# A change to a kernel

A Trainium2 kernel in raw Bass for eight cores. Each change is traced through the code before it is run; then its result is given, and at the end why.

## The inputs

From the reference program:

~~~python
kernel_name = 'mk_dlrm_tower_d1_rec_r8_9e8cac'
~~~

The reference program's inputs, by name, type and shape, before any split over the cores:

~~~text
dense_ctx: float32 [2048, 16]
ids: int32 [2048, 40]
tbl_0: float32 [12500, 32]
tbl_1: float32 [125000, 32]
tbl_2: float32 [12500, 32]
tbl_3: float32 [1250, 32]
tbl_4: float32 [125000, 32]
tbl_5: float32 [1250, 32]
tbl_6: float32 [1000, 32]
tbl_7: float32 [1250, 32]
tbl_8: float32 [1000, 32]
tbl_9: float32 [1250, 32]
tbl_10: float32 [1000, 32]
tbl_11: float32 [1000, 32]
tbl_12: float32 [1000, 32]
tbl_13: float32 [125000, 32]
tbl_14: float32 [125000, 32]
tbl_15: float32 [1000, 32]
tbl_16: float32 [12500, 32]
tbl_17: float32 [12500, 32]
tbl_18: float32 [1250, 32]
tbl_19: float32 [1000, 32]
tbl_20: float32 [12500, 32]
tbl_21: float32 [1000, 32]
tbl_22: float32 [1000, 32]
tbl_23: float32 [1000, 32]
tbl_24: float32 [125000, 32]
tbl_25: float32 [1000, 32]
tbl_26: float32 [12500, 32]
tbl_27: float32 [12500, 32]
tbl_28: float32 [125000, 32]
tbl_29: float32 [12500, 32]
tbl_30: float32 [12500, 32]
tbl_31: float32 [1000, 32]
tbl_32: float32 [1250, 32]
tbl_33: float32 [1000, 32]
tbl_34: float32 [12500, 32]
tbl_35: float32 [12500, 32]
tbl_36: float32 [1000, 32]
tbl_37: float32 [1000, 32]
tbl_38: float32 [12500, 32]
tbl_39: float32 [1000, 32]
W_top1: float32 [32, 512]
b_top1: float32 [512]
W_top2: float32 [512, 256]
b_top2: float32 [256]
W_top3: float32 [256, 1]
L0_rec_W: float32 [780, 32, 32]
L0_rec_dense_w: float32 [780, 16]
L0_rec_dense_b: float32 [16]
L0_rec_gamma: float32 [16]
L0_rec_beta: float32 [16]
~~~

## The kernel

This version passes the check below.

~~~python
from contextlib import ExitStack
import concourse.bass as bass
from concourse import mybir
F32 = mybir.dt.float32
F32R = mybir.dt.float32r
I32 = mybir.dt.int32
U16 = mybir.dt.uint16
ALU = mybir.AluOpType
ACT = mybir.ActivationFunctionType
CORES = 8
P = 128
BATCH = 2048
NB = BATCH // CORES
BT = NB // P
FIELDS = 40
E = 32
D = 16
LN_EPS = 0.001
HID1, HID2 = 512, 256
M1, M2 = HID1 // P, HID2 // P
CF = P // E
CHUNKS = FIELDS // CF
BATCHES = [(J, Is) for J in range(CHUNKS) for Is in [(I, I + 1) if I < J else (I,) for I in range(0, J + 1, 2)]]
OPS = [(J, [(r, I) for r in rs for I in Is if CF * I + r < CF * J + CF - 1]) for J, Is in BATCHES for rs in ((0, 1), (2, 3))]
NO, N_BATCH = len(OPS), len(BATCHES)
FIRST_BATCH = [min(b for b in range(N_BATCH) if BATCHES[b][0] == J) for J in range(CHUNKS)]
UNIT0 = [sum(len(us) for _, us in OPS[:o]) for o in range(NO)]
NU = sum(len(us) for _, us in OPS)
W_BLOCK0 = [J * (J + 1) // 2 for J in range(CHUNKS + 1)]
T_RING, PROD_RING, RED_LAG = 3, 6, 2
def tile_of(o, n):
    return (n + len(OPS[o - 1][1]) * (o % 2)) % CF
TILE_UNITS = [[UNIT0[o] + n for o in range(NO) for n in range(len(OPS[o][1])) if tile_of(o, n) == tile]
              for tile in range(CF)]
HOT_FIELDS = [6, 8, 10, 11, 12, 15, 19, 21, 22, 23, 25, 31, 33, 36, 37, 39, 3, 5, 7, 9]
GATHER_FIELDS = [f for f in range(FIELDS) if f not in HOT_FIELDS]
HOT_CHUNKS = (0, 1, 3, 4, 6)
GATHER_CHUNKS = (2, 5, 7, 8, 9)
HOT_K = {0: 8, 1: 8, 3: 8, 4: 8, 6: 10}
ONES = [(J, k) for J in HOT_CHUNKS for k in range(HOT_K[J])]
ONES_RING = 14
DVE_BEFORE = {
    (0, 0): 0, (0, 1): 0, (0, 2): 0, (0, 3): 0, (0, 4): 0, (0, 5): 0,
    (1, 0): 0, (1, 1): 0, (1, 2): 0, (1, 4): 2, (1, 5): 2, (1, 6): 2,
    (3, 0): 4, (3, 2): 4, (3, 4): 4, (3, 6): 6,
    (4, 0): 7, (4, 2): 8, (4, 3): 9, (4, 5): 10, (4, 6): 10,
    (6, 0): 16, (6, 2): 18, (6, 4): 19, (6, 6): 20, (6, 8): 21,
}
ACT_ONES = [q for q, block in enumerate(ONES) if block not in DVE_BEFORE]
ROW_BLOCKS = max(HOT_K.values())
_FIELDS_OF = {J: (HOT_FIELDS[CF * HOT_CHUNKS.index(J):] if J in HOT_CHUNKS else GATHER_FIELDS[CF * GATHER_CHUNKS.index(J):])[:CF]
              for J in range(CHUNKS)}
ORDER = [f for J in range(CHUNKS) for f in _FIELDS_OF[J]]
TBL0 = {J: sum(CF * HOT_K[i] for i in HOT_CHUNKS if i < J) for J in HOT_CHUNKS}
TBL_BLOCKS = sum(CF * HOT_K[i] for i in HOT_CHUNKS)
W_CHUNKS = [0, 3, 5, 7, 8, CHUNKS]
W_PARTS = [(W_BLOCK0[a], W_BLOCK0[b]) for a, b in zip(W_CHUNKS, W_CHUNKS[1:])]
DW_CHUNKS = [0, 4, 6, 8, CHUNKS]
DW_PARTS = [(UNIT0[2 * FIRST_BATCH[a]], UNIT0[2 * FIRST_BATCH[b]] if b < CHUNKS else NU)
            for a, b in zip(DW_CHUNKS, DW_CHUNKS[1:])]
LOADS = [
    ('idx', 0), ('ids', 0), ('table', 0), ('ids', 1), ('w', 0), ('table', 1), ('dw', 0), ('ids', 3), ('table', 3),
    ('ident', 0), ('w', 1), ('gathered', 2), ('ids', 4), ('table', 4), ('dw', 1), ('ids', 6), ('w', 2), ('table', 6),
    ('gathered', 5), ('dw', 2), ('w', 3), ('gathered', 7), ('w', 4), ('dw', 3), ('const', 0),
]
_COPY_AFTER = [2, 4, 6, 8, 11, 13, 16, 16, 16, 16]
ACT_STEPS = [step for n in range(len(ACT_ONES) + 1)
             for step in [('copy', J) for J in range(CHUNKS) if _COPY_AFTER[J] == n] + [('ones', q) for q in ACT_ONES[n:n + 1]]]
PIECES = {b: [] for b in range(-1, N_BATCH)}
PIECES[-1] = [('pick', ONES.index((0, k))) for k in range(HOT_K[0])]
for _J in range(1, CHUNKS):
    _first, _count = FIRST_BATCH[_J - 1], FIRST_BATCH[_J] - FIRST_BATCH[_J - 1]
    if _J in GATHER_CHUNKS:
        PIECES[FIRST_BATCH[_J] - 1].append(('rows', _J))
    else:
        for _k in range(HOT_K[_J]):
            PIECES[_first + _k * _count // HOT_K[_J]].append(('pick', ONES.index((_J, _k))))
PACE = 640
WARM_START, WARM_STATS, WARM_NORM = 22, 4, 3
def dlrm_tower(nc, dram, y_out):
    with ExitStack() as stack:
        def sb(name, shape, dt=F32):
            return stack.enter_context(nc.sbuf_tensor(name, shape, dt))
        def psum(name, shape):
            return stack.enter_context(nc.psum_tensor(name, shape, F32))
        def sem(name):
            return stack.enter_context(nc.semaphore(name))
        t_ps = psum("t_ps", [P, T_RING, 2, 2, NB])
        h_ps = psum("h_ps", [P, 512])
        plain_ps = psum("plain_ps", [P, 2, NB])
        w = sb("w", [P, W_BLOCK0[CHUNKS], P])
        dw = sb("dw", [P, NU * D])
        n_idx = len(GATHER_FIELDS) * BT
        idx = sb("idx", [P, n_idx + 2 * ROW_BLOCKS], I32)
        row_no = idx[:, n_idx:].bitcast(F32).rearrange("p (s k) -> p s k", s=2)
        x_rows = sb("x_rows", [P, len(GATHER_CHUNKS), BT, P])
        hot_ids = sb("hot_ids", [P, len(HOT_CHUNKS), CF * NB], U16)
        pace = sb("pace", [P, PACE], U16)
        hot_tbl = sb("hot_tbl", [P, TBL_BLOCKS, E])
        hot_ones = sb("hot_ones", [P, ONES_RING, CF, NB])
        one = sb("one", [P, 1])
        x_cols = sb("x_cols", [P, CHUNKS, NB])
        prod = sb("prod", [P, PROD_RING, CF, NB])
        ident = sb("ident", [P, P])
        warm = sb("warm", [P, NB], F32R)
        h_sb = sb("h_sb", [P, NB])
        sel_sb = sb("sel_sb", [P, D])
        sel_t = sb("sel_t", [D, P])
        centre = sb("centre", [D, P])
        sel_c = sb("sel_c", [P, P])
        stats = sb("stats", [P, BT, 6])
        mv = sb("mv", [P, BT, 2])
        eps = sb("eps", [P, 1])
        std = sb("std", [P, BT])
        inv = sb("inv", [P, BT])
        no_use, no_use2 = sb("no_use", [P, 1]), sb("no_use2", [P, 1])
        gamma_sb = sb("gamma_sb", [P, 1])
        cat_t = sb("cat_t", [P, NB])
        y_sb = sb("y_sb", [1, NB])
        b1_sb = sb("b1_sb", [P, M1])
        spare = hot_ones[:].rearrange("p q c b -> p (q c b)")
        a1 = spare[:, 0:M1 * NB].rearrange("p (m b) -> p m b", m=M1)
        a2 = spare[:, M1 * NB:(M1 + M2) * NB].rearrange("p (m b) -> p m b", m=M2)
        scaled, normed = [spare[:, (M1 + M2 + n) * NB:(M1 + M2 + n + 1) * NB] for n in (0, 1)]
        w2_sb = spare[:, 2048:2048 + M1 * HID2].rearrange("p (m h) -> p m h", m=M1)
        w1_sb = spare[:, 3072:3072 + P]
        b2_sb = sb("b2_sb", [P, M2])
        w3_sb = sb("w3_sb", [P, M2])
        s_ids = sem("s_ids")
        s_ident_in = sem("s_ident_in")
        s_dw = [sem(f"s_dw{n}") for n in range(len(DW_PARTS))]
        s_const = sem("s_const")
        s_hot_ids = {J: sem(f"s_hot_ids{J}") for J in HOT_CHUNKS}
        s_hot_tbl = {J: sem(f"s_hot_tbl{J}") for J in HOT_CHUNKS}
        s_ones_dve = sem("s_ones_dve")
        s_ones_act = sem("s_ones_act")
        s_far = sem("s_far")
        s_one = sem("s_one")
        s_pace = sem("s_pace")
        s_picked = sem("s_picked")
        s_w = [sem(f"s_w{n}") for n in range(len(W_PARTS))]
        s_x = {J: sem(f"s_x{J}") for J in GATHER_CHUNKS}
        s_warm = sem("s_warm")
        s_plain = sem("s_plain")
        s_cols = sem("s_cols")
        s_t = sem("s_t")
        s_prod = sem("s_prod")
        s_red = sem("s_red")
        s_ones = sem("s_ones")
        s_h = sem("s_h")
        s_z = sem("s_z")
        s_eps = sem("s_eps")
        s_stats = sem("s_stats")
        s_var = sem("s_var")
        s_inv = sem("s_inv")
        s_centre = sem("s_centre")
        s_sel_c = sem("s_sel_c")
        s_centred = sem("s_centred")
        s_scaled = sem("s_scaled")
        s_inv_cols = sem("s_inv_cols")
        s_normed = sem("s_normed")
        s_std = sem("s_std")
        s_h1 = sem("s_h1")
        s_a1_act = sem("s_a1_act")
        s_a1_dve = sem("s_a1_dve")
        s_h2 = sem("s_h2")
        s_a2_act = sem("s_a2_act")
        s_a2_dve = sem("s_a2_dve")
        s_yps = sem("s_yps")
        s_y = sem("s_y")
        s_out = sem("s_out")
        CONSTS = [(sel_sb[:], "sel"), (sel_t[:], "sel_t"), (centre[:], "centre"), (gamma_sb[:], "gamma"),
                  (cat_t[:], "ctx_in"), (w1_sb, "w1"), (b1_sb[:], "b1"), (w2_sb, "w2"),
                  (b2_sb[:], "b2"), (w3_sb[:], "w3")]
        N_CONST = len(CONSTS)
        GATHERED = 16 * BT * CF
        def slots_of(o):
            n = len(OPS[o][1])
            if len(BATCHES[o // 2][1]) == 1:
                return t_ps[:, o % T_RING, 0:n, 0, :]
            return t_ps[:, o % T_RING].rearrange("p n s b -> p (n s) b")[:, 0:n, :]
        t_banks = t_ps[:].rearrange("p o n s b -> p (o n) (s b)")
        z_ps = plain_ps[:, 0, 0:BT * D].rearrange("p (t d) -> p t d", d=D)
        sel_c_ps = plain_ps[:, 1, 0:P]
        centred_ps = t_banks[:, 0, 0:NB]
        inv_ps = t_banks[:, 1, 0:NB]
        h1_ps = [t_banks[:, 2 + m, 0:NB] for m in range(M1)]
        h2_ps = [[t_banks[:, 0, 0:P], t_banks[:, 1, 0:P]], [h_ps[:, 0:P], plain_ps[:, 0, 0:P]]]
        y_ps = [t_banks[0:1, 2, 0:P], t_banks[0:1, 3, 0:P]]
        block = stack.enter_context(nc.Block())
        def load(step, n):
            if step == 'ids':
                h = HOT_CHUNKS.index(n)
                nc.sync.dma_start(hot_ids[:, h, :],
                                  dram["hot_ids"][h:h + 1, :].to_broadcast([P, CF * NB])).then_inc(s_hot_ids[n], 16)
            elif step == 'gathered':
                nc.sync.wait_ge(s_x[n], GATHERED)
            elif step == 'ident':
                nc.sync.dma_start(ident[:, :], dram["ident"]).then_inc(s_ident_in, 16)
            elif step == 'idx':
                nc.sync.dma_start(idx[:, :], dram["ids_in"]).then_inc(s_ids, 16)
            elif step == 'table':
                b0, b1 = TBL0[n], TBL0[n] + CF * HOT_K[n]
                nc.sync.dma_start(hot_tbl[:, b0:b1, :].rearrange("p b e -> p (b e)"),
                                  dram["hot_tables"][:, b0 * E:b1 * E]).then_inc(s_hot_tbl[n], 16)
            elif step == 'w':
                g0, g1 = W_PARTS[n]
                nc.sync.dma_start(w[:, g0:g1, :].rearrange("p g c -> p (g c)"), dram["w"][:, g0 * P:g1 * P]).then_inc(s_w[n], 16)
            else:
                cols = slice(DW_PARTS[n][0] * D, DW_PARTS[n][1] * D)
                nc.sync.dma_start(dw[:, cols], dram["dw"][:, cols]).then_inc(s_dw[n], 16)
        @block.sync
        def _(sp):
            for step, n in LOADS:
                if step != 'const':
                    load(step, n)
                    continue
                sp.wait_ge(s_picked, len(ONES))
                for dst, src in CONSTS:
                    sp.dma_start(dst, dram[src]).then_inc(s_const, 16)
            sp.wait_ge(s_y, BT)
            sp.dma_start(y_out, y_sb[:, :]).then_inc(s_out, 16)
            sp.wait_ge(s_out, 16)
        @block.gpsimd
        def _(pool):
            pool.wait_ge(s_ids, 16)
            for n, J in enumerate(GATHER_CHUNKS):
                for t in range(BT):
                    for c in range(CF):
                        at = (n * BT + t) * CF + c
                        if at:
                            if at > 1:
                                pool.wait_ge(s_pace, at - 1)
                            nc.gpsimd.memset(pace[:, :], 1).then_inc(s_pace, 1)
                        pool.indirect_dma_start(
                            x_rows[:, n, t, E * c:E * c + E], None, dram[f"tbl_{ORDER[CF * J + c]}"],
                            bass.IndirectOffsetOnAxis(ap=idx[:, at:at + 1], axis=0),
                        ).then_inc(s_x[J], 16)
        @block.scalar
        def _(act):
            def copy_y(t):
                act.wait_ge(s_yps, t + 1)
                nc.scalar.activation(y_sb[:, t * P:t * P + P], y_ps[t], ACT.Copy).then_inc(s_y, 1)
            act.wait_ge(s_one, 1)
            nc.scalar.activation(no_use[:, :], one[:, :], ACT.Abs)
            act.wait_ge(s_ids, 16)
            made = 0
            for step, n in ACT_STEPS:
                if step == 'copy':
                    if n in GATHER_CHUNKS:
                        act.wait_ge(s_plain, sum(J in GATHER_CHUNKS for J in range(n + 1)))
                    else:
                        act.wait_ge(s_picked, ONES.index((n, HOT_K[n] - 1)) + 1)
                    nc.scalar.activation(x_cols[:, n, :], plain_ps[:, 0, :], ACT.Copy).then_inc(s_cols, 1)
                    continue
                J, k = ONES[n]
                if made == 0 or ONES[ACT_ONES[made - 1]][0] != J:
                    act.wait_ge(s_hot_ids[J], 16)
                if n >= ONES_RING:
                    act.wait_ge(s_picked, n + 1 - ONES_RING)
                block = hot_ones[:, n % ONES_RING].rearrange("p c b -> p (c b)")
                nc.scalar.activation(block, hot_ids[:, HOT_CHUNKS.index(J), :], ACT.Abs,
                                     bias=row_no[:, 1, k:k + 1]).then_inc(s_far, 1)
                made += 1
                act.wait_ge(s_far, made)
                nc.scalar.activation(block, block, ACT.Relu, bias=one[:, 0:1], scale=-1.0).then_inc(s_ones_act, 1)
            act.wait_ge(s_const, 16 * N_CONST)
            act.wait_ge(s_eps, 1)
            nc.scalar.activation(no_use2[:, :], eps[:, :], ACT.Sqrt)
            act.wait_ge(s_centre, 1)
            nc.scalar.activation(sel_c[:, :], sel_c_ps, ACT.Copy).then_inc(s_sel_c, 1)
            act.wait_ge(s_red, NO)
            nc.scalar.activation(h_sb[:, :], h_ps[:, 0:NB], ACT.Copy).then_inc(s_h, 1)
            act.wait_ge(s_var, 1)
            nc.scalar.activation(std[:, :], mv[:, :, 1], ACT.Sqrt, bias=eps[:, :]).then_inc(s_std, 1)
            for m in range(0, M1, 2):
                act.wait_ge(s_h1, m + 1)
                nc.scalar.activation(a1[:, m, :], h1_ps[m], ACT.Relu, bias=b1_sb[:, m:m + 1]).then_inc(s_a1_act, 1)
            for t in range(BT):
                act.wait_ge(s_h2, M2 * t + 1)
                nc.scalar.activation(a2[:, 0, t * P:t * P + P], h2_ps[t][0], ACT.Relu,
                                     bias=b2_sb[:, 0:1]).then_inc(s_a2_act, 1)
                if t:
                    copy_y(t - 1)
            copy_y(BT - 1)
        @block.vector
        def _(dve):
            nc.vector.memset(one[:, :], 1.0).then_inc(s_one, 1)
            nc.vector.memset(warm[:, :].bitcast(F32), 1.0).then_inc(s_warm, 1)
            nc.vector.memset(h_ps[:, 0:NB], 1.0).then_inc(s_ones, 1)
            nc.vector.memset(eps[:, :], LN_EPS).then_inc(s_eps, 1)
            def ones(q):
                J, k = ONES[q]
                if k == 0:
                    dve.wait_ge(s_hot_ids[J], 16)
                if q >= ONES_RING:
                    dve.wait_ge(s_picked, q + 1 - ONES_RING)
                nc.vector.tensor_scalar(hot_ones[:, q % ONES_RING].rearrange("p c b -> p (c b)"),
                                        hot_ids[:, HOT_CHUNKS.index(J), :], row_no[:, 0, k:k + 1], None,
                                        ALU.is_equal).then_inc(s_ones_dve, 1)
            dve.wait_ge(s_ids, 16)
            for o, (J, units) in enumerate(OPS):
                n = len(units)
                for block, before in DVE_BEFORE.items():
                    if before == o:
                        ones(ONES.index(block))
                if o == 2 * FIRST_BATCH[J]:
                    dve.wait_ge(s_cols, J + 1)
                dve.wait_ge(s_t, o + 1)
                if o >= PROD_RING:
                    dve.wait_ge(s_red, o + 1 - PROD_RING)
                xj = x_cols[:, J, :].rearrange("p (u b) -> p u b", u=1).to_broadcast([P, n, NB])
                nc.vector.tensor_tensor(prod[:, o % PROD_RING, 0:n, :], slots_of(o), xj, ALU.mult).then_inc(s_prod, 1)
            dve.wait_ge(s_z, 1)
            for t in range(BT):
                last = nc.vector.bn_stats(stats[:, t, :], z_ps[:, t, :])
            last.then_inc(s_stats, 1)
            dve.wait_ge(s_stats, 1)
            for t in range(BT):
                last = nc.vector.bn_aggr(mv[:, t, :], stats[:, t, :])
            last.then_inc(s_var, 1)
            dve.wait_ge(s_const, 16 * N_CONST)
            dve.wait_ge(s_centred, 1)
            nc.vector.tensor_scalar(scaled, centred_ps, gamma_sb[:, 0:1], None, ALU.mult).then_inc(s_scaled, 1)
            dve.wait_ge(s_std, 1)
            nc.vector.reciprocal(inv[:, :], std[:, :]).then_inc(s_inv, 1)
            dve.wait_ge(s_scaled, 1)
            dve.wait_ge(s_inv_cols, 1)
            nc.vector.tensor_tensor(normed, inv_ps, scaled, ALU.mult).then_inc(s_normed, 1)
            for m in range(1, M1, 2):
                dve.wait_ge(s_h1, m + 1)
                nc.vector.tensor_scalar(a1[:, m, :], h1_ps[m], b1_sb[:, m:m + 1], 0.0, ALU.add, ALU.max).then_inc(s_a1_dve, 1)
            for t in range(BT):
                dve.wait_ge(s_h2, M2 * t + 2)
                nc.vector.tensor_scalar(a2[:, 1, t * P:t * P + P], h2_ps[t][1], b2_sb[:, 1:2], 0.0, ALU.add,
                                        ALU.max).then_inc(s_a2_dve, 1)
        @block.tensor
        def _(pe):
            def keep_up(n, spare):
                for _ in range(n):
                    nc.tensor.matmul(spare, warm[:, 0:P], warm[:, :], start=True, stop=True)
            def pick(q):
                J, k = ONES[q]
                if k == 0:
                    pe.wait_ge(s_hot_tbl[J], 16)
                    if J:
                        pe.wait_ge(s_cols, J)
                if (J, k) in DVE_BEFORE:
                    pe.wait_ge(s_ones_dve, sum(block in DVE_BEFORE for block in ONES[:q + 1]))
                else:
                    pe.wait_ge(s_ones_act, ACT_ONES.index(q) + 1)
                for c in range(CF):
                    last = nc.tensor.matmul(plain_ps[E * c:E * c + E, 0, :], hot_tbl[:, TBL0[J] + c * HOT_K[J] + k, :],
                                            hot_ones[:, q % ONES_RING, c, :], start=(k == 0), stop=(k == HOT_K[J] - 1),
                                            tile_position=(0, E * c))
                last.then_inc(s_picked, 1)
            def rows(J):
                if J == GATHER_CHUNKS[0]:
                    pe.wait_ge(s_ident_in, 16)
                pe.wait_ge(s_cols, J)
                pe.wait_ge(s_x[J], GATHERED)
                for t in range(BT):
                    last = nc.tensor.transpose(plain_ps[:, 0, t * P:t * P + P], x_rows[:, GATHER_CHUNKS.index(J), t, :],
                                               ident[:, :])
                last.then_inc(s_plain, 1)
            def interact(b):
                J, Is = BATCHES[b]
                pair = (2 * b, 2 * b + 1)
                for n, (first, _) in enumerate(W_PARTS):
                    if b == FIRST_BATCH[J] and W_BLOCK0[J] == first:
                        pe.wait_ge(s_w[n], 16)
                if J in Is:
                    pe.wait_ge(s_cols, J + 1)
                for slot, I in enumerate(Is):
                    for o in pair:
                        if slot == 0 and o >= T_RING:
                            pe.wait_ge(s_prod, o + 1 - T_RING)
                        mine = [r for r, of in OPS[o][1] if of == I]
                        for r in mine:
                            rows = slice(E * r, E * r + E)
                            last = nc.tensor.matmul(t_ps[:, o % T_RING, r % 2, slot, :], w[rows, W_BLOCK0[J] + I, :],
                                                    x_cols[rows, I, :], start=True, stop=True, tile_position=(E * r, 0))
                        if slot == len(Is) - 1:
                            last.then_inc(s_t, 1)
            def reduce(o):
                pe.wait_ge(s_prod, o + 1)
                if o == 0:
                    pe.wait_ge(s_ones, 1)
                for part, (first, _) in enumerate(DW_PARTS):
                    if UNIT0[o] == first:
                        pe.wait_ge(s_dw[part], 16)
                for n in range(len(OPS[o][1])):
                    u, tile = UNIT0[o] + n, tile_of(o, n)
                    last = nc.tensor.matmul(h_ps[E * tile:E * tile + D, 0:NB], dw[:, u * D:u * D + D],
                                            prod[:, o % PROD_RING, n, :], start=(u == TILE_UNITS[tile][0]),
                                            stop=(u == TILE_UNITS[tile][-1]), tile_position=(0, E * tile))
                last.then_inc(s_red, 1)
            def pieces(b):
                for piece, n in PIECES[b]:
                    if piece == 'pick':
                        pick(n)
                    else:
                        rows(n)
            pe.wait_ge(s_warm, 1)
            keep_up(WARM_START, plain_ps[:, 1, :])
            for b in range(N_BATCH):
                if b == 0:
                    pieces(-1)
                interact(b)
                if b >= RED_LAG:
                    reduce(2 * (b - RED_LAG))
                    reduce(2 * (b - RED_LAG) + 1)
                pieces(b)
            pe.wait_ge(s_const, 16 * N_CONST)
            pe.wait_ge(s_cols, CHUNKS)
            nc.tensor.matmul(sel_c_ps, sel_t[:, :], centre[:, :], start=True, stop=True).then_inc(s_centre, 1)
            for o in range(2 * (N_BATCH - RED_LAG), NO):
                reduce(o)
            def output(t):
                for m in range(M2):
                    pe.wait_ge(s_a2_dve if m else s_a2_act, t + 1)
                    last = nc.tensor.matmul(y_ps[t], w3_sb[:, m:m + 1], a2[:, m, t * P:t * P + P],
                                            start=(m == 0), stop=(m == M2 - 1))
                last.then_inc(s_yps, 1)
            def first_layer(m, values, start):
                rows = slice(2 * D * m, 2 * D * m + 2 * D)
                return nc.tensor.matmul(h1_ps[m], w1_sb[rows, :], values[rows, :], start=start, stop=not start,
                                        tile_position=(2 * D * m, 0))
            for m in range(M1):
                first_layer(m, cat_t, True)
            pe.wait_ge(s_sel_c, 1)
            pe.wait_ge(s_h, 1)
            for t in range(BT):
                last = nc.tensor.matmul(z_ps[:, t, :], h_sb[:, t * P:t * P + P], sel_sb[:, :], start=True, stop=True)
            last.then_inc(s_z, 1)
            nc.tensor.matmul(centred_ps, sel_c[:, :], h_sb[:, :], start=True, stop=True).then_inc(s_centred, 1)
            keep_up(WARM_STATS, h_ps[:, NB:2 * NB])
            pe.wait_ge(s_inv, 1)
            for t in range(BT):
                last = nc.tensor.matmul(inv_ps[:, t * P:t * P + P], inv[:, t:t + 1].to_broadcast([P, P]), ident[:, :],
                                        start=True, stop=True)
            last.then_inc(s_inv_cols, 1)
            keep_up(WARM_NORM, h_ps[:, NB:2 * NB])
            pe.wait_ge(s_normed, 1)
            for m in range(M1):
                first_layer(m, normed, False).then_inc(s_h1, 1)
            for t in range(BT):
                rows = slice(t * P, t * P + P)
                for q in range(M1):
                    if t == 0:
                        pe.wait_ge(s_a1_dve if q % 2 else s_a1_act, q // 2 + 1)
                    for m in range(M2):
                        last = nc.tensor.matmul(h2_ps[t][m], w2_sb[:, q, m * P:m * P + P], a1[:, q, rows],
                                                start=(q == 0), stop=(q == M1 - 1))
                        if q == M1 - 1:
                            last.then_inc(s_h2, 1)
                if t:
                    output(t - 1)
            output(BT - 1)
def kernel(**inputs):
    import numpy as np
    from concourse.bass_utils import run_bass_kernel_spmd
    nc = bass.Bass("TRN2", target_bir_lowering=False)
    x = {n: np.ascontiguousarray(a) for n, a in inputs.items()}
    assert all(x[f"tbl_{f}"].shape[0] <= P * HOT_K[J] for J in HOT_CHUNKS for f in _FIELDS_OF[J])
    ids = x["ids"][:, ORDER].reshape(CORES, BT, P, CHUNKS, CF)
    low = np.ascontiguousarray(ids).view(np.uint16)[..., 0::2]
    low = low.reshape(CORES, BT, P, CHUNKS, CF)
    hot_ids = low[:, :, :, list(HOT_CHUNKS)].transpose(0, 3, 4, 1, 2).reshape(CORES, len(HOT_CHUNKS), CF * NB)
    ids = ids[:, :, :, list(GATHER_CHUNKS)].transpose(0, 2, 3, 1, 4).reshape(CORES, P, len(GATHER_FIELDS) * BT)
    beta = np.broadcast_to(x["L0_rec_beta"].reshape(D, 1), (CORES, D, NB))
    ctx = np.tile(np.concatenate([beta, x["dense_ctx"].reshape(CORES, NB, D).transpose(0, 2, 1)], axis=1), (1, M1, 1))
    pair = {}
    for i in range(FIELDS):
        for j in range(i + 1, FIELDS):
            pair[i, j] = len(pair)
    w = np.zeros((CF, E, W_BLOCK0[CHUNKS], CF, E), np.float32)
    dw_units = np.zeros((CF, NU, D), np.float32)
    for o, (J, units) in enumerate(OPS):
        for n, (r, I) in enumerate(units):
            for c in range(CF):
                if CF * I + r < CF * J + c:
                    a, b = ORDER[CF * I + r], ORDER[CF * J + c]
                    p = pair[min(a, b), max(a, b)]
                    w[r, :, W_BLOCK0[J] + I, c] = x["L0_rec_W"][p] if a < b else x["L0_rec_W"][p].T
                    dw_units[c, UNIT0[o] + n] = x["L0_rec_dense_w"][p]
    dw = np.repeat(dw_units.reshape(CF, NU * D), E, axis=0)
    hot_tables = np.zeros((TBL_BLOCKS, P, E), np.float32)
    for J in HOT_CHUNKS:
        for c, f in enumerate(_FIELDS_OF[J]):
            rows = np.zeros((HOT_K[J] * P, E), np.float32)
            rows[:x[f"tbl_{f}"].shape[0]] = x[f"tbl_{f}"]
            b0 = TBL0[J] + c * HOT_K[J]
            hot_tables[b0:b0 + HOT_K[J]] = rows.reshape(HOT_K[J], P, E)
    hot_tables = hot_tables.transpose(1, 0, 2).reshape(P, TBL_BLOCKS * E)
    row_no = np.arange(P * ROW_BLOCKS, dtype=np.float32).reshape(ROW_BLOCKS, P).T
    row_no = np.ascontiguousarray(np.concatenate([row_no, -row_no], axis=1))
    sel = np.zeros((P, D), np.float32)
    for r in range(CF):
        sel[E * r:E * r + D] = np.eye(D, dtype=np.float32)
    sel[D] = x["L0_rec_dense_b"]
    centre, gamma = np.zeros((D, P), np.float32), np.zeros((P, 1), np.float32)
    for m in range(M1):
        centre[:, 2 * D * m:2 * D * m + D] = np.eye(D) - 1 / D
        gamma[2 * D * m:2 * D * m + D, 0] = x["L0_rec_gamma"].reshape(D)
    shared = {
        **{f"tbl_{f}": x[f"tbl_{f}"] for f in GATHER_FIELDS}, "hot_tables": hot_tables,
        "w": w.reshape(P, -1), "dw": dw, "sel": sel, "sel_t": sel.T, "centre": centre,
        "gamma": gamma,
        "w1": x["W_top1"].reshape(2 * D, M1, P).transpose(1, 0, 2).reshape(P, P), "b1": x["b_top1"].reshape(M1, P).T,
        "w2": x["W_top2"].reshape(M1, P, HID2).transpose(1, 0, 2), "b2": x["b_top2"].reshape(M2, P).T,
        "w3": x["W_top3"].reshape(M2, P).T, "ident": np.eye(P, dtype=np.float32),
    }
    shared = {n: np.ascontiguousarray(a) for n, a in shared.items()}
    by_core = [{**shared, "ids_in": np.ascontiguousarray(np.concatenate([ids[c], row_no.view(np.int32)], axis=1)),
                "hot_ids": np.ascontiguousarray(hot_ids[c]), "ctx_in": np.ascontiguousarray(ctx[c])}
               for c in range(CORES)]
    dram = {n: nc.dram_tensor(f"{n}_dram", a.shape, mybir.dt.from_np(a.dtype), kind="ExternalInput").ap()
            for n, a in by_core[0].items()}
    y = nc.dram_tensor("y", (1, NB), F32, kind="ExternalOutput").ap()
    dlrm_tower(nc, dram, y)
    r = run_bass_kernel_spmd(nc, [{f"{n}_dram": a for n, a in arrays.items()} for arrays in by_core],
                             core_ids=list(range(CORES)))
    return np.concatenate([r.results[c]["y"].reshape(NB, 1) for c in range(CORES)])
~~~

## The check

Each version is built for the chip and then run in the instruction-level simulator with its race detector on. The run must end, and the outputs must be finite and agree with the reference within bounds. A version can fail by a data race, a semaphore race, a deadlock, NaN or inf, wrong values, a read of memory that it has not written, or a refusal by the build. The simulator fills memory that was never written with NaN and refuses most reads of bytes that still belong to an earlier tile. The race detector takes semaphore waits and drains, with what follows from them, as order. Queue order serves between TensorE's matmuls and transposes, except in the row-tile case below; on another engine it does not order a compute instruction's write after an earlier compute instruction's read, whatever the distance. It also counts as data races, when nothing orders them, two engines on one PSUM bank and 32-partition quadrant, reads included; two matmuls from different row tiles of one tiling mode into one bank and quadrant; and two Pool instructions in which different Q7 cores both read or both write the same 16 partitions, the cores being counted from each operand's start partition. A wait on an engine's compute instruction covers its earlier compute instructions. Most reads of SBUF or PSUM bytes last written under another tensor's name are refused, padding included.

## Change 1, to the kernel above

~~~diff
--- before.py
+++ after.py
@@ -5,6 +5,7 @@
 F32R = mybir.dt.float32r
 I32 = mybir.dt.int32
 U16 = mybir.dt.uint16
+BF16 = mybir.dt.bfloat16
 ALU = mybir.AluOpType
 ACT = mybir.ActivationFunctionType
 CORES = 8
@@ -38,7 +39,7 @@
 GATHER_CHUNKS = (2, 5, 7, 8, 9)
 HOT_K = {0: 8, 1: 8, 3: 8, 4: 8, 6: 10}
 ONES = [(J, k) for J in HOT_CHUNKS for k in range(HOT_K[J])]
-ONES_RING = 14
+ONES_RING = 16
 DVE_BEFORE = {
     (0, 0): 0, (0, 1): 0, (0, 2): 0, (0, 3): 0, (0, 4): 0, (0, 5): 0,
     (1, 0): 0, (1, 1): 0, (1, 2): 0, (1, 4): 2, (1, 5): 2, (1, 6): 2,
@@ -46,6 +47,9 @@
     (4, 0): 7, (4, 2): 8, (4, 3): 9, (4, 5): 10, (4, 6): 10,
     (6, 0): 16, (6, 2): 18, (6, 4): 19, (6, 6): 20, (6, 8): 21,
 }
+DVE_SPLIT = {0: 0, 1: 0, 3: 4}
+POOL_SPLIT = {4: 6, 6: 14}
+POOL_PARTS = {J: CF * HOT_K[J] // 8 for J in POOL_SPLIT}
 ACT_ONES = [q for q, block in enumerate(ONES) if block not in DVE_BEFORE]
 ROW_BLOCKS = max(HOT_K.values())
 _FIELDS_OF = {J: (HOT_FIELDS[CF * HOT_CHUNKS.index(J):] if J in HOT_CHUNKS else GATHER_FIELDS[CF * GATHER_CHUNKS.index(J):])[:CF]
@@ -60,14 +64,14 @@
             for a, b in zip(DW_CHUNKS, DW_CHUNKS[1:])]
 LOADS = [
     ('idx', 0), ('ids', 0), ('table', 0), ('ids', 1), ('w', 0), ('table', 1), ('dw', 0), ('ids', 3), ('table', 3),
-    ('ident', 0), ('w', 1), ('gathered', 2), ('ids', 4), ('table', 4), ('dw', 1), ('ids', 6), ('w', 2), ('table', 6),
+    ('ident', 0), ('table', 4), ('w', 1), ('gathered', 2), ('ids', 4), ('dw', 1), ('ids', 6), ('w', 2), ('table', 6),
     ('gathered', 5), ('dw', 2), ('w', 3), ('gathered', 7), ('w', 4), ('dw', 3), ('const', 0),
 ]
 _COPY_AFTER = [2, 4, 6, 8, 11, 13, 16, 16, 16, 16]
 ACT_STEPS = [step for n in range(len(ACT_ONES) + 1)
              for step in [('copy', J) for J in range(CHUNKS) if _COPY_AFTER[J] == n] + [('ones', q) for q in ACT_ONES[n:n + 1]]]
 PIECES = {b: [] for b in range(-1, N_BATCH)}
-PIECES[-1] = [('pick', ONES.index((0, k))) for k in range(HOT_K[0])]
+PIECES[-1] = [('first', 0)]
 for _J in range(1, CHUNKS):
     _first, _count = FIRST_BATCH[_J - 1], FIRST_BATCH[_J] - FIRST_BATCH[_J - 1]
     if _J in GATHER_CHUNKS:
@@ -97,7 +101,8 @@
         hot_ids = sb("hot_ids", [P, len(HOT_CHUNKS), CF * NB], U16)
         pace = sb("pace", [P, PACE], U16)
         hot_tbl = sb("hot_tbl", [P, TBL_BLOCKS, E])
-        hot_ones = sb("hot_ones", [P, ONES_RING, CF, NB])
+        hot_ones = sb("hot_ones", [P, ONES_RING, CF, NB], BF16)
+        hot_rest = sb("hot_rest", [P, TBL_BLOCKS, E])
         one = sb("one", [P, 1])
         x_cols = sb("x_cols", [P, CHUNKS, NB])
         prod = sb("prod", [P, PROD_RING, CF, NB])
@@ -118,7 +123,7 @@
         cat_t = sb("cat_t", [P, NB])
         y_sb = sb("y_sb", [1, NB])
         b1_sb = sb("b1_sb", [P, M1])
-        spare = hot_ones[:].rearrange("p q c b -> p (q c b)")
+        spare = hot_ones[:].rearrange("p q c b -> p (q c b)").bitcast(F32)
         a1 = spare[:, 0:M1 * NB].rearrange("p (m b) -> p m b", m=M1)
         a2 = spare[:, M1 * NB:(M1 + M2) * NB].rearrange("p (m b) -> p m b", m=M2)
         scaled, normed = [spare[:, (M1 + M2 + n) * NB:(M1 + M2 + n + 1) * NB] for n in (0, 1)]
@@ -132,6 +137,8 @@
         s_const = sem("s_const")
         s_hot_ids = {J: sem(f"s_hot_ids{J}") for J in HOT_CHUNKS}
         s_hot_tbl = {J: sem(f"s_hot_tbl{J}") for J in HOT_CHUNKS}
+        s_rest = {J: sem(f"s_rest{J}") for J in HOT_CHUNKS}
+        s_split = {J: sem(f"s_split{J}") for J in HOT_CHUNKS}
         s_ones_dve = sem("s_ones_dve")
         s_ones_act = sem("s_ones_act")
         s_far = sem("s_far")
@@ -187,6 +194,10 @@
         h1_ps = [t_banks[:, 2 + m, 0:NB] for m in range(M1)]
         h2_ps = [[t_banks[:, 0, 0:P], t_banks[:, 1, 0:P]], [h_ps[:, 0:P], plain_ps[:, 0, 0:P]]]
         y_ps = [t_banks[0:1, 2, 0:P], t_banks[0:1, 3, 0:P]]
+        def halves(tbl):
+            return [tbl[:].bitcast(BF16).rearrange("p b (e two) -> p b e two", two=2)[:, :, :, n] for n in (0, 1)]
+        upper, (low, mid) = halves(hot_tbl)[1], halves(hot_rest)
+        PARTS = (upper, mid, low)
         block = stack.enter_context(nc.Block())
         def load(step, n):
             if step == 'ids':
@@ -224,14 +235,35 @@
         @block.gpsimd
         def _(pool):
             pool.wait_ge(s_ids, 16)
+            paced = 0
+            def hold_apart(gap):
+                nonlocal paced
+                for J, first in POOL_SPLIT.items():
+                    part, n = gap - first, POOL_PARTS[J]
+                    if not 0 <= part < 2 * n:
+                        continue
+                    if part == 0:
+                        pool.wait_ge(s_hot_tbl[J], 16)
+                    b0 = TBL0[J] + 8 * (part % n)
+                    b = slice(b0, b0 + 8)
+                    if part < n:
+                        nc.gpsimd.tensor_tensor(hot_rest[:, b, :], hot_tbl[:, b, :], upper[:, b, :],
+                                                ALU.subtract).then_inc(s_rest[J], 1)
+                    else:
+                        pool.wait_ge(s_rest[J], part - n + 1)
+                        nc.gpsimd.tensor_tensor(low[:, b, :], hot_rest[:, b, :], mid[:, b, :],
+                                                ALU.subtract).then_inc(s_split[J], 1)
+                    return
+                if paced:
+                    pool.wait_ge(s_pace, paced)
+                nc.gpsimd.memset(pace[:, :], 1).then_inc(s_pace, 1)
+                paced += 1
             for n, J in enumerate(GATHER_CHUNKS):
                 for t in range(BT):
                     for c in range(CF):
                         at = (n * BT + t) * CF + c
                         if at:
-                            if at > 1:
-                                pool.wait_ge(s_pace, at - 1)
-                            nc.gpsimd.memset(pace[:, :], 1).then_inc(s_pace, 1)
+                            hold_apart(at - 1)
                         pool.indirect_dma_start(
                             x_rows[:, n, t, E * c:E * c + E], None, dram[f"tbl_{ORDER[CF * J + c]}"],
                             bass.IndirectOffsetOnAxis(ap=idx[:, at:at + 1], axis=0),
@@ -298,12 +330,21 @@
                 nc.vector.tensor_scalar(hot_ones[:, q % ONES_RING].rearrange("p c b -> p (c b)"),
                                         hot_ids[:, HOT_CHUNKS.index(J), :], row_no[:, 0, k:k + 1], None,
                                         ALU.is_equal).then_inc(s_ones_dve, 1)
+            def split(J):
+                b = slice(TBL0[J], TBL0[J] + CF * HOT_K[J])
+                dve.wait_ge(s_hot_tbl[J], 16)
+                nc.vector.tensor_tensor(hot_rest[:, b, :], hot_tbl[:, b, :], upper[:, b, :], ALU.subtract).then_inc(s_rest[J], 1)
+                dve.wait_ge(s_rest[J], 1)
+                nc.vector.tensor_tensor(low[:, b, :], hot_rest[:, b, :], mid[:, b, :], ALU.subtract).then_inc(s_split[J], 1)
             dve.wait_ge(s_ids, 16)
             for o, (J, units) in enumerate(OPS):
                 n = len(units)
-                for block, before in DVE_BEFORE.items():
-                    if before == o:
-                        ones(ONES.index(block))
+                for J_hot in HOT_CHUNKS:
+                    for block, before in DVE_BEFORE.items():
+                        if block[0] == J_hot and before == o:
+                            ones(ONES.index(block))
+                    if DVE_SPLIT.get(J_hot) == o:
+                        split(J_hot)
                 if o == 2 * FIRST_BATCH[J]:
                     dve.wait_ge(s_cols, J + 1)
                 dve.wait_ge(s_t, o + 1)
@@ -339,21 +380,35 @@
             def keep_up(n, spare):
                 for _ in range(n):
                     nc.tensor.matmul(spare, warm[:, 0:P], warm[:, :], start=True, stop=True)
-            def pick(q):
+            def pick(q, parts=(0, 1, 2)):
                 J, k = ONES[q]
-                if k == 0:
+                if k == 0 and parts[0] == 0:
                     pe.wait_ge(s_hot_tbl[J], 16)
                     if J:
                         pe.wait_ge(s_cols, J)
-                if (J, k) in DVE_BEFORE:
-                    pe.wait_ge(s_ones_dve, sum(block in DVE_BEFORE for block in ONES[:q + 1]))
-                else:
-                    pe.wait_ge(s_ones_act, ACT_ONES.index(q) + 1)
-                for c in range(CF):
-                    last = nc.tensor.matmul(plain_ps[E * c:E * c + E, 0, :], hot_tbl[:, TBL0[J] + c * HOT_K[J] + k, :],
-                                            hot_ones[:, q % ONES_RING, c, :], start=(k == 0), stop=(k == HOT_K[J] - 1),
-                                            tile_position=(0, E * c))
-                last.then_inc(s_picked, 1)
+                if parts[0] == 0:
+                    if (J, k) in DVE_BEFORE:
+                        pe.wait_ge(s_ones_dve, sum(block in DVE_BEFORE for block in ONES[:q + 1]))
+                    else:
+                        pe.wait_ge(s_ones_act, ACT_ONES.index(q) + 1)
+                for part in parts:
+                    if k == 0 and part:
+                        n = POOL_PARTS.get(J, 1)
+                        if part == 1:
+                            pe.wait_ge(s_rest[J], n)
+                        else:
+                            pe.wait_ge(s_split[J], n)
+                    for c in range(CF):
+                        last = nc.tensor.matmul(plain_ps[E * c:E * c + E, 0, :],
+                                                PARTS[part][:, TBL0[J] + c * HOT_K[J] + k, :],
+                                                hot_ones[:, q % ONES_RING, c, :], start=(k == 0 and part == 0),
+                                                stop=(k == HOT_K[J] - 1 and part == 2), tile_position=(0, E * c))
+                if parts[-1] == 2:
+                    last.then_inc(s_picked, 1)
+            def pick_first():
+                for part in range(3):
+                    for q in range(HOT_K[0]):
+                        pick(q, (part,))
             def rows(J):
                 if J == GATHER_CHUNKS[0]:
                     pe.wait_ge(s_ident_in, 16)
@@ -397,7 +452,9 @@
                 last.then_inc(s_red, 1)
             def pieces(b):
                 for piece, n in PIECES[b]:
-                    if piece == 'pick':
+                    if piece == 'first':
+                        pick_first()
+                    elif piece == 'pick':
                         pick(n)
                     else:
                         rows(n)
~~~

### Trace

1. The diff in order.
   - `BF16` is added.
   - `ONES_RING` goes from 14 to 16, so slot indices and the `s_picked` waits move.
   - `DVE_SPLIT`, `POOL_SPLIT` and `POOL_PARTS` are new.
   - In `LOADS`, `('table', 4)` moves before `('w', 1)` and `('gathered', 2)`.
   - `PIECES[-1]` becomes `('first', 0)`.
   - `hot_ones` becomes BF16, `hot_rest` is new, and `spare` is a F32 bitcast.
   - `s_rest` and `s_split` are new (ten semaphores), as are `halves` and `PARTS`.
   - Pool's memset gaps become `hold_apart`, which does subtractions in some gaps.
   - DVE gains `split(J)` and a nested loop for `ones`.
   - PE's `pick` runs three parts, and `pick_first` orders them by part.

2. Space. `hot_ones` was 14·4·256·4 = 57344 B and is now 16·4·256·2 = 32768 B. `hot_rest` adds 168·32·4 = 21504 B. The sum 54272 is below 57344, so the total shrinks.

3. `spare`: 16384 BF16 elements give 8192 F32 elements. The highest use is `w1_sb` at 3072..3199. Does a constant land on a slot still read? Bytes 0..12799 cover slots 0 to 6, last holding q = 32..38. SP has `sp.wait_ge(s_picked, len(ONES))`, 42, before any constant DMA. ACT and DVE wait for `s_const` before writing `a1`, `a2`, `scaled` and `normed`. The bytes keep the tensor `hot_ones`. Closed.

4. One-hot values in BF16. DVE `is_equal` gives 0 or 1. ACT stores |id − row| in BF16 and then takes Relu(1 − d). A distance of 0 stays 0, 1 stays 1, and 257 rounds but stays above 1, so the result is exactly 1 or 0. In and out BF16 in SBUF are ordinary for ACT.

5. The split. `halves(hot_tbl)[1]` is the high 16 bits of each word, a truncated BF16 with 8 significant bits. `hot_tbl - upper` is exact, at most 16 bits, in `hot_rest`. `mid` is its high half. `low[:, b, :] = hot_rest - mid` has at most 8 bits, so BF16 holds it exactly. It is written into the low half of the same word. Does the in-place write spoil its input? Each element's word is read before its own low half is written, with the same element order, and `tensor_tensor` has no 2-port mode (the Trainium skill's VectorE page). The high half is not touched, so `mid` survives. The three products sum back to the fp32 row. Padded rows are 0.

6. Operand legality. Both matmul operands are BF16: stationary `[128, 32]` with step 2, moving `[128, 256]`, F32 PSUM output. Column tile (0, 32c) matches `plain_ps[E*c...]`. Pool's subtraction has only SBUF operands, all from partition 0, so each Q7 core keeps its own 16 partitions. DVE's two SBUF inputs start in the same quadrant, so the hang rule is not met.

7. DVE split order. `split` waits `s_hot_tbl[J]` 16, writes `hot_rest` and increments `s_rest`, waits `s_rest[J]` 1, then writes `low` and increments `s_split`. Read-after-write is ordered. No earlier reader of that `hot_rest` range exists.

8. PE readers. Part 0 waits `s_hot_tbl[J]`. Part 1 at k = 0 waits `s_rest[J]`, part 2 waits `s_split[J]`. Later k of the same J follow in PE order. Suspicion: PE reads `mid` of J = 0 after `s_rest[0]` only, while DVE may be writing `low` of the same words. `mid` covers bytes 2 and 3 of each word and `low` bytes 0 and 1, so no byte is shared. A detector that compared bounding ranges would object, but the check speaks of accesses to the same memory, and byte by byte there is none.

9. Pool counts. `POOL_PARTS` is 4·8/8 = 4 for J = 4, and 4·10/8 = 5 for J = 6. Gaps run 0..38. J = 4 takes gaps 6..13: parts 0..3 subtract `upper`, parts 4..7 wait `s_rest[4]` 1..4 and subtract `mid`. J = 6 takes 14..23, with waits 1..5. Blocks: 4·8 = 32 = TBL range of J = 4; 5·8 = 40 = that of J = 6. PE waits for 4 and 5. All increments of one semaphore come from one engine, which is strict FIFO, and the values agree. The remaining gaps do a memset after `s_pace` reaches `paced`, which counts exactly the earlier memsets, so writes of `pace` stay ordered.

10. Does Pool deadlock against SP? Gap 6 stands before gather 7, the eighth of chunk 2, and waits `s_hot_tbl[4]`. SP issues `('table', 4)` before `('gathered', 2)`, which is the reason for the move. Gap 14 stands before gather 15, the eighth of chunk 5, and waits `s_hot_tbl[6]`. `('table', 6)` follows `('gathered', 2)` (gathers 0..7, already issued) and precedes `('gathered', 5)`. No cycle. Pool waits on nothing from PE, so `s_split[4]` and `s_split[6]` always arrive.

11. DVE against PE. FIRST_BATCH is 0, 1, 2, 4, 6, 9, 12, 16, 20, 25. At o = 0 DVE makes six blocks of J = 0, splits 0, makes (1,0..2) (q = 8..10, no ring wait), and splits 1. None of this waits on PE. `pick_first` waits on `s_ones_dve` up to 6, `s_ones_act` up to 2, `s_rest[0]` and `s_split[0]`. J = 1 is picked in pieces(0). At o = 4 DVE makes (3,0), (3,2), (3,4), needing `s_picked` 1, 3, 5, already met by J = 0, then splits 3. PE picks J = 3 in pieces(2); before it interact(2) needs `s_prod` 3 at most and reduce(0), reduce(1) need 2, all earlier than o = 4. Middle: (4,0), q = 24, waits `s_picked` 9 before op 7. Last: (6,8), q = 40, waits 25 before op 21. Each ring wait is two lower than before.

12. Is the DVE count still in order? `s_ones_dve` counts blocks in ONES order. The nested loop goes by J within each o, and the dictionary is in that order, so issue order is unchanged.

13. Ring reuse in `pick_first`. Part 0, then 1, then 2 run over q = 0..7, and `s_picked` rises only at part 2. When it reaches 1, every read of slot 0 is done, so q = 16 may overwrite it. Ordinary `pick` increments after part 2 as well, and (1,3..7) follow. ACT's q = 17 waits `s_picked` 2.

14. PSUM flags. `start` is true only at k = 0 and part 0, once per column tile in its own quadrant, which clears the bank bits there. Every later part adds. Before J ≥ 1, `pe.wait_ge(s_cols, J)` is kept under `parts[0] == 0`. ACT's copy waits `s_picked` 8 for J = 0, after the last part.

15. Weighing. No fault was found. The riskiest new access is PE reading `mid` under `s_rest` beside the write of `low`. The element step of 2 in `halves`, which keeps the bytes disjoint, closes it. Next are the size-changing bitcasts, whose shapes work out, and the Pool waits, closed by the moved `('table', 4)`. The forecast is a pass.

Verdict before the run: it passes the check (chance of passing: 84 in 100).

### Result

The version passed the check. It also gave the right result on a Trainium2 chip.

## Why change 1 passed

A near version deadlocked:

~~~text
DeadlockException: Deadlock detected!
simulate(): machine quiescent with 5 timeline(s) still parked — deadlock:
  Core 0: PL waits for SP, SP waits for PL.
  Core 0: PL is stuck at I-104 (EventSemaphore, just before kernel.py:250): s_hot_tbl4 (Sem115) is 0 and must be >= 16. SP I-59 (DMACopy, kernel.py:215) would add 16, but comes 2 instructions after I-57, where SP is stuck.
  Core 0: SP is stuck at I-57 (EventSemaphore, just before kernel.py:205): s_x2 (Sem138) is 80 and must be >= 128. PL I-107 (DMACopy, kernel.py:267) would add 16, but comes 3 instructions after I-104, where PL is stuck; 2 more instructions would add to it.
[cut]
~~~

From that version to this one:

~~~diff
--- before.py
+++ after.py
@@ -49,5 +49,5 @@
 }
 DVE_SPLIT = {0: 0, 1: 0, 3: 4}
-POOL_SPLIT = {4: 4, 6: 12}
+POOL_SPLIT = {4: 6, 6: 14}
 POOL_PARTS = {J: CF * HOT_K[J] // 8 for J in POOL_SPLIT}
 ACT_ONES = [q for q, block in enumerate(ONES) if block not in DVE_BEFORE]
@@ -65,5 +65,5 @@
 LOADS = [
     ('idx', 0), ('ids', 0), ('table', 0), ('ids', 1), ('w', 0), ('table', 1), ('dw', 0), ('ids', 3), ('table', 3),
-    ('ident', 0), ('w', 1), ('gathered', 2), ('ids', 4), ('table', 4), ('dw', 1), ('ids', 6), ('w', 2), ('table', 6),
+    ('ident', 0), ('table', 4), ('w', 1), ('gathered', 2), ('ids', 4), ('dw', 1), ('ids', 6), ('w', 2), ('table', 6),
     ('gathered', 5), ('dw', 2), ('w', 3), ('gathered', 7), ('w', 4), ('dw', 3), ('const', 0),
 ]
~~~

The place most likely to break is the new wait of Pool on a table load. `hold_apart` runs the first J = 4 subtraction at gap 6, before gather 7, after `pool.wait_ge(s_hot_tbl[J], 16)`. SP issues its loads in `LOADS` order and stops at `('gathered', 2)` until `s_x[2]` reaches 128, which takes gathers 0 to 7. Here `('table', 4)` stands before `('gathered', 2)`, so the load is issued without any gather.

In the near version it stood after. The message shows both sides: Pool waits for `s_hot_tbl4` at 0, and SP waits at I-57 for `s_x2`, which is 80, five gathers. The first split was then at gap 4, before gather 5, so 5 · 16 = 80 agrees. Moving the start to gap 6 alone would likely still deadlock, with seven gathers and 112 of 128 (not run). The moved load is what removes the cycle.

For J = 6, gap 14 needs `('table', 6)`, which waits only on chunk 2's eight gathers, all issued by then.

The deciding rule comes from the code and the message: a wait must not stand ahead of the instruction that its own signal depends on. The values hold too: `upper`, `mid` and `low` carry 8 significant bits each, so their three products rebuild the fp32 row. The chip result was also right.

The trace in hindsight. The forecast was right. Step 10 decided it: it set gap 6 against `('gathered', 2)` and named the moved `('table', 4)`, which is the cycle that the near version's message prints.

One slip, in step 11: "PE picks J = 3 in pieces(2)". `_first` is 2 and `_count` is 2, so k = 0 to 3 fall in `PIECES[2]` and k = 4 to 7 in `PIECES[3]`. The conclusion stands, since the ring waits 1, 3 and 5 are met by J = 0 picks.

The pass settles step 8's doubt for the detector: reading `mid` beside the write of `low` in the same words was not reported.

To carry over. When a compute step that waits for a load is put among gathers, and the loading queue itself waits for those gathers, count the gathers issued before the step and check that the load is queued ahead of any wait that needs more of them.
